# A change to a kernel

A Trainium2 kernel in raw Bass for eight cores. Each change is traced through the code before it is run; then its result is given, and at the end why.

## The inputs

From the reference program:

~~~python
kernel_name = 'mk_sandwich_d1_jaxref_1024_b5df21'
~~~

The reference program's inputs, by name, type and shape, before any split over the cores:

~~~text
L0_attn_x: float32 [4, 4096, 1024]
L0_attn_w_qkv: float32 [3072, 1024]
L0_attn_b_qkv: float32 [3072]
L0_attn_w_out: float32 [1024, 1024]
L0_attn_b_out: float32 [1024]
L0_attn_omega: float32 [2, 16, 64, 32]
L0_attn_quad_nodes: float32 [2]
L0_attn_quad_weights: float32 [2]
L0_ffn_rail_maker: float32 [4, 64, 16, 16]
L0_ffn_rail_up_proj: float32 [4, 64, 64, 16]
L0_ffn_w_cproj: float32 [1024, 16384]
~~~

## The kernel

This version passes the check below. Parts that the changes do not touch are left out, as marked.

~~~python
import numpy as np
from collections import Counter
from contextlib import ExitStack
import concourse.bass as bass
import concourse.mybir as mybir
from concourse.bass_utils import run_bass_kernel_spmd
F32 = mybir.dt.float32
BF16 = mybir.dt.bfloat16
AF = mybir.ActivationFunctionType
ALU = mybir.AluOpType
AP = bass.AP
B, T, DM = 4, 4096, 1024
NOWN = 2048
DB = 8
EPS = 1e-5
E20 = float(np.exp(np.float32(20.0)))
EM20 = float(np.exp(np.float32(-20.0)))
INV_SQRT32 = float(np.float32(1.0) / np.float32(np.sqrt(np.float32(32.0))))
NSCALE = float(2.0 ** 20)
LN_NS_HALF = float(10.0 * np.log(2.0))
NB, NC = 16, 8
NT = 16
NG = 16
STR = [(g, tb) for tb in range(4) for g in range(2)] + [(g, tb) for g in range(2, NG) for tb in range(4)]
NSTR = len(STR)
NA = 6
SEMS = (
    "din", "deye", "dcst", "dcs2", "dwk0", "dwk1", "dwv0", "dwv1", "dwq", "dwo", "drt", "dbf", "dlo",
    "dxl0", "dxl1", "dao0", "dao1", "dai0", "dai1", "dxt0", "dxt1", "dx10", "dx11", "dl3",
    "dwc0", "dwc1", "dlt", "dxr0", "dxr1", "dxr2", "dxr3", "dout",
    "v_sv", "a_sv", "v_ini", "a_hi", "v_lo", "v_cst", "v_st1", "a_rs1", "v_lnx", "p_tx", "v_tx", "a_tx",
    "p_k", "a_zk", "a_sqk", "p_nk", "v_nk", "a_rnk", "p_mk", "v_znk", "a_fk", "v_fk",
    "p_tk", "v_tk", "p_q", "a_zq", "a_sqq", "p_nq", "v_nq", "a_rnq", "p_bq", "v_znq", "p_mq",
    "a_fq", "v_fq", "p_v", "a_v", "p_S", "a_S", "p_ks", "v_ks", "p_x", "v_A", "p_c", "v_ctx",
    "p_tc", "v_tc", "p_o", "a_o", "v_sh", "v_s2", "a_r2", "v_x1", "v_s3", "a_r3", "v_lt",
    "p_tl", "a_tl", "p_rb", "v_rb", "p_ra", "a_ge", "p_cp", "v_oa", "v_sm", "a_rf", "v_nmf",
    "a_ap", "v_fin",
)
HEADS = ((0, 6), (6, 12), (12, 16))
def p_order(b):
    if b < 0:
        return []
    if b == 0:
        return ([("TX", 0, 0), ("TX", 0, 1)] + [("K", 0, i) for i in range(4)]
                + [("TX", 1, 0), ("TX", 1, 1)] + [("K", 1, i) for i in range(4)]
# ... lines 46 to 120 left out
P_USE = [u for b in range(-1, NB + 1) for u in p_order(b)]
F_USE = [u for b in range(NB + 1) for u in f_order(b)]
P_BANK = {u: i % 3 for i, u in enumerate(P_USE)}
F_BANK = {u: i % 2 for i, u in enumerate(F_USE)}
def v_count(b, j):
    if b < 2:
        return 4 * (j // 2) + 2 * b + j % 2 + 1
    return 4 * b + j + 1
def nk_count(b, h):
    return 2 * b + h + 1 if b < NC else NC + b + 1
def build_nc():
    nc = bass.Bass("TRN2", target_bir_lowering=False)
    def dram_in(name, shape):
        return nc.dram_tensor(name, list(shape), F32, kind="ExternalInput")
# ... lines 135 to 145 left out
    wcT = dram_in("wcT", (16384, DM))
# ... lines 147 to 152 left out
    y_out = nc.dram_tensor("y_out", [NOWN, DM], F32, kind="ExternalOutput")
    x1_dr = nc.dram_tensor("x1_dr", [NOWN, DM], F32)
    ao_dr = nc.dram_tensor("ao_dr", [NOWN, DM], F32)
    ln3_dr = nc.dram_tensor("ln3_dr", [4 * 128, DM], BF16)
    es = ExitStack()
    with es:
        def sb(n, shp, dt):
            return es.enter_context(nc.sbuf_tensor(n, list(shp), dt))
# ... lines 161 to 176 left out
        cst_b = sb("cst_b", (128, 3), F32)
        nc.const_aps.register(F32, EPS, cst_b[:, 0:1])
        nc.const_aps.register(F32, LN_NS_HALF, cst_b[:, 2:3])
        st6 = sb("st6", (128, 24), F32)
        mv1 = sb("mv1", (128, 4), F32)
        rs1 = sb("rs1", (128, 4), F32)
        st2 = sb("st2", (128, 12), F32)
        mv2 = sb("mv2", (128, 2 * NT), F32)
        mv3 = sb("mv3", (128, 4), F32)
        rs2 = sb("rs2", (128, 2 * NT), F32)
        rs3 = sb("rs3", (128, 4), F32)
        cm2 = sb("cm2", (128, NT), F32)
        smf = sb("smf", (128, 12), F32)
        rsf = sb("rsf", (128, 12), F32)
        kc_run = sb("kc_run", (128, 8), F32)
        dnm = sb("dnm", (128, 12), F32)
        nrmK = sb("nrmK", (128, 32), F32)
        rnK = sb("rnK", (128, 32), F32)
        es_rmt = ExitStack()
        rmt_bf = es_rmt.enter_context(nc.sbuf_tensor("rmt_bf", [16, 4096], BF16))
        es_rmt.close()
        xt = [sb("xt0", (128, DM), F32), sb("xt1", (128, DM), F32)]
        ai = [sb("ai0", (128, DM), F32), sb("ai1", (128, DM), F32)]
        lnt = [sb("lnt0", (128, DM), BF16), sb("lnt1", (128, DM), BF16)]
        S = {s: es.enter_context(nc.semaphore("sem_" + s)) for s in SEMS}
        with nc.psum_tensor("psS", [128, 512], F32) as psS, \
             nc.psum_tensor("psX", [128, 1024], F32) as psX, \
             nc.psum_tensor("psF0", [128, 512], F32) as psF0, \
             nc.psum_tensor("psF1", [128, 512], F32) as psF1, \
             nc.psum_tensor("psP0", [128, 512], F32) as psP0, \
             nc.psum_tensor("psP1", [128, 512], F32) as psP1, \
             nc.psum_tensor("psP2", [128, 512], F32) as psP2:
            psF, psP = [psF0, psF1], [psP0, psP1, psP2]
        with nc.psum_tensor("ps_below", [128, 5 * 512], F32), \
             nc.psum_tensor("psPt0", [128, 1024], BF16) as psPt0, \
             nc.psum_tensor("psPt1", [128, 1024], BF16) as psPt1, \
             nc.psum_tensor("psPt2", [128, 1024], BF16) as psPt2:
            psPt = [psPt0, psPt1, psPt2]
        psB = es.enter_context(nc.psum_tensor("psB", [128, 2048], F32))
        psZ = es.enter_context(nc.psum_tensor("psZ", [128, 2048], F32))
        es_attn = ExitStack()
        def sba(n, shp, dt):
            return es_attn.enter_context(nc.sbuf_tensor(n, list(shp), dt))
# ... lines 220 to 235 left out
        def sbo(n, shp, dt):
            return es_own.enter_context(nc.sbuf_tensor(n, list(shp), dt))
# ... lines 238 to 251 left out
        with nc.sbuf_tensor("rut_bf", [16, 16384], BF16) as rut_bf:
            pass
        with nc.sbuf_tensor("bvo_f", [1, 2 * DM], F32) as bvo_f, \
             nc.sbuf_tensor("bvo_lo", [1, 2 * DM], BF16) as bvo_lo:
# ... lines 256 to 259 left out
        wcb = [wc0, sb("wc1", (128, 8 * 1024), BF16)]
        l3 += [sb("l3_%d" % i, (128, 4 * 1024), BF16) for i in range(2, 4)]
        hb = [sb("h%d" % i, (128, 8 * 512), BF16) for i in range(3)]
        oacc = sb("oacc", (128, 16 * 1024), F32)
        x1t = [xt[0], ai[0], xt[1], ai[1]]
        def tensor_program(t):
            n = Counter()
            heldP, heldF = {}, {}
            def p_bank(use, freed, count):
                assert P_USE[n["P"]] == use
                n["P"] += 1
                k = P_BANK[use]
                if k in heldP:
                    t.wait_ge(S[heldP[k][0]], heldP[k][1])
                heldP[k] = (freed, count)
                return k
            def f_bank(use, freed, count):
                assert F_USE[n["F"]] == use
                n["F"] += 1
                k = F_BANK[use]
                if k in heldF:
                    t.wait_ge(S[heldF[k][0]], heldF[k][1])
                heldF[k] = (freed, count)
                return psF[k]
            def turn(bank, src):
                for db in range(DB):
                    m = t.transpose(psPt[bank][:, db * 128:(db + 1) * 128],
                                    src[:, db * 128:(db + 1) * 128], eye_bf[:, :])
                return m
            def tx(b, tt):
                freed = ("v_tx", 2 * b + tt + 1) if b <= NC else ("a_tx", 2 * (b - NC - 1) + tt + 1)
                k = p_bank(("TX", b, tt), *freed)
                t.wait_ge(S["v_lnx"], 2 * b + tt + 1)
                turn(k, lnx[tt]).then_inc(S["p_tx"], 1)
            def tk(a, c):
                k = p_bank(("TK", a, c), "v_tk", 2 * (a - NC) + c + 1)
                t.wait_ge(S["v_fk"], 2 * a + 2)
                turn(k, kT[a % 2][:, c * 1024:c * 1024 + 1024]).then_inc(S["p_tk"], 1)
            def tc(a, c):
                k = p_bank(("TC", a, c), "v_tc", 2 * (a - NC) + c + 1)
                t.wait_ge(S["v_ctx"], 6 * (a - NC) + 3 * c + 3)
                turn(k, ctx[c]).then_inc(S["p_tc"], 1)
            def tl(k):
                bank = p_bank(("TL", 0, k), "a_tl", k + 1)
                t.wait_ge(S["v_lt"], k + 1)
                turn(bank, lnt[k % 2]).then_inc(S["p_tl"], 1)
            def proj(k, w, b, i, jj):
                for db in range(DB):
                    c = db * 1024 + (2 * i + jj) * 128
                    m = t.matmul(psP[k][:, jj * 256:(jj + 1) * 256], w[:, c:c + 128],
                                 AP(xT[b % 2], db * 128, [[2048, 128], [1024, 2], [1, 128]]),
                                 start=(db == 0), stop=(db == DB - 1))
                return m
# ... lines 313 to 327 left out
            def proj_q(b, i, jj):
                if jj == 0:
                    p_bank(("Q", b, i), "a_zq", 4 * (b - NC) + i + 1)
                    if b == NC and i == 0:
                        t.wait_ge(S["dwq"], 16)
                m = proj(P_BANK["Q", b, i], wq_bf, b, i, jj)
                if jj:
                    m.then_inc(S["p_q"], 1)
# ... lines 336 to 352 left out
            def norm_k(b, h, halves):
                ps = f_bank(("NK", b, h), "v_nk", nk_count(b, h))
                t.wait_ge(S["a_sqk"], 2 * b + halves[-1] + 1)
                for hf in halves:
                    for tt in range(2):
                        for q in range(4):
                            sc, c = (4 * hf + q) * 256 + tt * 128, 16 * hf + 8 * tt + 2 * q
                            m = t.matmul(ps[:, c:c + 2], sq[:, sc:sc + 128], sel2_bf[:, :],
                                         start=True, stop=True)
                m.then_inc(S["p_nk"], 1)
            def om_k(b, u):
                h, tt = u // 2, u % 2
                ps = f_bank(("MK", b, u), "v_znk", 4 * b + u + 1)
                t.wait_ge(S["a_zk"], 4 * b + 2 * h + 2)
                for q in range(4):
                    jb = 4 * h + q
                    m = t.matmul(ps[:, q * 128:(q + 1) * 128],
                                 zK[:, jb * 256 + tt * 128:jb * 256 + tt * 128 + 128],
                                 omega_bf[:, jb * 128:(jb + 1) * 128], start=True, stop=True)
                m.then_inc(S["p_mk"], 1)
            def norm_q(b):
                ps = f_bank(("NQ", b, 0), "v_nq", b - NC + 1)
                t.wait_ge(S["a_sqq"], 2 * (b - NC) + 2)
                for jb in range(8):
                    g = jb % 4
                    m = t.matmul(ps[32 * g:32 * g + 32, 0:256], selN_bf[:, jb * 32:jb * 32 + 32],
                                 sq[:, jb * 256:(jb + 1) * 256], start=(jb < 4), stop=(jb >= 4),
                                 tile_position=(0, 32 * g), skip_group_check=True)
                m.then_inc(S["p_nq"], 1)
            def spread(ps, rn, i):
                for jj in range(2):
                    jb = 2 * i + jj
                    m = t.matmul(ps[:, jj * 256:(jj + 1) * 256], selT_bf[:, jb * 128:(jb + 1) * 128],
                                 rn[:, :], start=True, stop=True)
                return m
            def spread_q(a, i):
                ps = f_bank(("BQ", a, i), "v_znq", 4 * (a - NC) + i + 1)
                t.wait_ge(S["a_rnq"], a - NC + 1)
                spread(ps, rnQ, i).then_inc(S["p_bq"], 1)
            def om(ps, zn, i):
                for jj in range(2):
                    jb = 2 * i + jj
                    c = (i % 2) * 512 + jj * 256
                    m = t.matmul(ps[:, jj * 256:(jj + 1) * 256], omega_bf[:, jb * 128:(jb + 1) * 128],
                                 zn[:, c:c + 256], start=True, stop=True)
                return m
            def om_q(a, i):
                ps = f_bank(("MQ", a, i), "a_fq", 4 * (a - NC) + i + 1)
                t.wait_ge(S["v_znq"], 4 * (a - NC) + i + 1)
                om(ps, znQ, i).then_inc(S["p_mq"], 1)
# ... lines 403 to 417 left out
            def key_sums(a, c, chunks):
                n["ks"] += 1
                ps = f_bank(("KS", a, c), "v_ks", n["ks"])
                t.wait_ge(S["v_fk"], 2 * a + 2)
                for p in range(8):
                    for cc in chunks:
                        kc = cc * 1024 + p * 128
                        m = t.matmul(ps[:, p:p + 1], kT[a % 2][:, kc:kc + 128], onec[:, :],
                                     start=(cc == chunks[0]), stop=(cc == chunks[-1]))
                m.then_inc(S["p_ks"], 1)
# ... lines 428 to 443 left out
            def context(a, c, g):
                u = 6 * (a - NC) + 3 * c + g
                ps = psP[p_bank(("C", a, 3 * c + g), "v_ctx", u + 1)]
                t.wait_ge(S["v_A"], 4 * (a - NC) + 2 * c + (1 if g == 0 else 2))
                t.wait_ge(S["a_S"], 1 + 2 * (a - NC) + c)
                t.wait_ge(S["v_ks"], NC + 2 * (a - NC) + c)
# ... lines 450 to 475 left out
            def rails_build(r):
                if r:
                    t.wait_ge(S["v_rb"], r)
                else:
                    t.wait_ge(S["drt"], 32)
                for q in range(8):
                    for rg in range(4):
                        fc = (r * 8 + q) * 4 + rg
                        hr = (fc // 32) * 64 + 2 * (fc % 32)
                        m = t.matmul(psX[rg * 32:(rg + 1) * 32, q * 128:(q + 1) * 128],
# ... lines 486 to 488 left out
                                     skip_group_check=True)
                m.then_inc(S["p_rb"], 1)
            t.wait_ge(S["deye"], 16)
            tx(0, 0)
# ... lines 493 to 708 left out
            def rails_batch(k):
# ... lines 710 to 712 left out
                if k:
                    t.wait_ge(S["a_ge"], k)
                if st == 0:
                    t.wait_ge(S["dlt"], 16 * 4)
                t.wait_ge(S["a_tl"], n["tl"])
                for rg in range(4):
                    m = t.matmul(psZ[:, rg * 512:(rg + 1) * 512],
                                 railsM[rg * 32:(rg + 1) * 32, (c0 // 4) * 128:(c0 // 4) * 128 + 128],
                                 AP(l3[tb], rg * 32 * 4096 + ((c0 // 4) % 8) * 128,
                                    [[4096, 32], [1024, 4], [1, 128]]),
                                 start=True, stop=True, tile_position=(rg * 32, 0))
                m.then_inc(S["p_ra"], 1)
                n["ra"] += 1
            def late_tl(k):
                t.wait_ge(S["a_ge"], n["ra"])
                t.wait_ge(S["v_lt"], k + 1)
                turn(0, lnt[k % 2]).then_inc(S["p_tl"], 1)
                n["tl"] = k + 1
            def c_proj(T):
                st, tt = T // 4, T % 4
                grp = STR[st][0]
                if tt == 0:
                    t.wait_ge(S["dwc%d" % (grp % 2)], 16 * (grp // 2 + 1))
                if T >= 2:
                    t.wait_ge(S["v_oa"], T - 1)
                for cc in range(8):
                    if tt == 0 and cc % 4 == 0:
                        t.wait_ge(S["a_ge"], 2 * st + cc // 4 + 1)
                    for oh in range(2):
                        c = (T % 2) * 1024 + oh * 512
                        m = t.matmul(psB[:, c:c + 512],
                                     hb[st % 3][:, cc * 512 + tt * 128:cc * 512 + tt * 128 + 128],
                                     wcb[grp % 2][:, cc * 1024 + oh * 512:cc * 1024 + oh * 512 + 512],
                                     start=(cc == 0), stop=(cc == 7))
                m.then_inc(S["p_cp"], 1)
            t.wait_ge(S["a_o"], 4 * NC)
            t.wait_ge(S["v_A"], 4 * NC)
# ... lines 750 to 763 left out
        def vector_program(v):
            def stats(dst, src, slot):
                v.bn_stats(st6[:, 12 * slot:12 * slot + 6], src[:, 0:512])
                v.bn_stats(st6[:, 12 * slot + 6:12 * slot + 12], src[:, 512:1024])
                v.drain()
                return v.bn_aggr(dst, st6[:, 12 * slot:12 * slot + 12])
            def ln1_stats(b, tt):
                v.wait_ge(S["dxl%d" % tt], 16 * (b + 1))
                stats(mv1[:, 2 * tt:2 * tt + 2], xl[tt], tt).then_inc(S["v_st1"], 1)
            def ln1_apply(b, tt):
                v.wait_ge(S["a_rs1"], b + 1)
                if b:
                    v.wait_ge(S["p_tx"], 2 * (b - 1) + tt + 1)
                v.tensor_scalar(lnx[tt][:, :], xl[tt][:, :], mv1[:, 2 * tt:2 * tt + 1],
                                rs1[:, 2 + tt:3 + tt], op0=ALU.subtract,
                                op1=ALU.mult).then_inc(S["v_lnx"], 1)
            def tx(b, tt):
                v.wait_ge(S["p_tx"], 2 * b + tt + 1)
                if b >= 2:
                    v.wait_ge(S["p_v"], v_count(b - 2, 3))
                v.tensor_copy(xT[b % 2][:, tt * 1024:tt * 1024 + 1024],
                              psPt[P_BANK["TX", b, tt]][:, :]).then_inc(S["v_tx"], 1)
            def tk(a, c):
                v.wait_ge(S["p_tk"], 2 * (a - NC) + c + 1)
                if a > NC:
                    v.wait_ge(S["p_x"], 4 * (a - NC))
                v.tensor_copy(kf[:, c * 1024:c * 1024 + 1024],
                              psPt[P_BANK["TK", a, c]][:, :]).then_inc(S["v_tk"], 1)
            def tc(a, c):
                v.wait_ge(S["p_tc"], 2 * (a - NC) + c + 1)
                if a > NC:
                    v.wait_ge(S["p_o"], 4 * (a - 1 - NC) + 2 * c + 2)
                v.tensor_copy(ctxT[c][:, :], psPt[P_BANK["TC", a, c]][:, :]).then_inc(S["v_tc"], 1)
            def norm_k(b, h, halves):
                c = slice(16 * halves[0], 16 * halves[-1] + 16)
                v.wait_ge(S["p_nk"], nk_count(b, h))
                v.tensor_scalar(nrmK[:, c], psF[F_BANK["NK", b, h]][:, c],
                                1e-24, NSCALE, op0=ALU.max, op1=ALU.mult).then_inc(S["v_nk"], 1)
            def norm_q(b):
                v.wait_ge(S["p_nq"], b - NC + 1)
                v.tensor_scalar(nrmQ[:, :], psF[F_BANK["NQ", b, 0]][:, 0:256], 1e-24, NSCALE,
                                op0=ALU.max, op1=ALU.mult).then_inc(S["v_nq"], 1)
            def zn_k(b, u):
                h, tt = u // 2, u % 2
                v.wait_ge(S["p_mk"], 4 * b + u + 1)
                if tt == 0:
                    v.wait_ge(S["a_rnk"], nk_count(b, h))
                    if b or h:
                        v.wait_ge(S["a_fk"], 2 * b + h)
                v.tensor_tensor(AP(pk, tt * 512, [[1024, 128], [64, 8], [1, 64]]),
                                AP(psF[F_BANK["MK", b, u]], 0, [[512, 128], [64, 8], [1, 64]]),
                                AP(rnK, 16 * h + 8 * tt, [[32, 128], [1, 8], [0, 64]]),
                                op=ALU.mult).then_inc(S["v_znk"], 1)
            def zn_q(a, i):
                u = 4 * (a - NC) + i
                v.wait_ge(S["p_bq"], u + 1)
                if u >= 2:
                    v.wait_ge(S["p_mq"], u - 1)
                v.tensor_tensor(znQ[:, (i % 2) * 512:(i % 2) * 512 + 512], zQ[:, i * 512:i * 512 + 512],
                                psF[F_BANK["BQ", a, i]][:, :], op=ALU.mult).then_inc(S["v_znq"], 1)
            def feat_k(b, h):
                v.wait_ge(S["a_fk"], 2 * b + h + 1)
                if h == 0 and b >= 2:
                    v.wait_ge(S["p_S"], 2 * (b - 1))
                    v.wait_ge(S["p_ks"], b - 1 if b - 2 < NC else NC + 2 * (b - 1 - NC))
                v.tensor_scalar(eK[:, :], eK[:, :], E20, EM20, op0=ALU.min, op1=ALU.max)
                v.drain()
                v.tensor_tensor(AP(kT[b % 2], h * 512, [[2048, 128], [1024, 2], [1, 512]]),
                                AP(sK, 0, [[1024, 128], [512, 2], [1, 512]]),
                                AP(eK, 0, [[1024, 128], [512, 2], [1, 512]]),
                                op=ALU.mult).then_inc(S["v_fk"], 1)
            def feat_q(a, i):
                v.wait_ge(S["a_fq"], 4 * (a - NC) + i + 1)
                if a > NC and i == 0:
                    v.wait_ge(S["p_c"], 6 * (a - NC))
                e = eQ[:, (i % 2) * 512:(i % 2) * 512 + 512]
                s = sQ[:, (i % 2) * 512:(i % 2) * 512 + 512]
                v.tensor_scalar(e, e, E20, EM20, op0=ALU.min, op1=ALU.max)
                v.drain()
                v.tensor_tensor(qf[:, i * 512:i * 512 + 512], s, e,
                                op=ALU.mult).then_inc(S["v_fq"], 1)
            def key_sums(a, c, k):
                v.wait_ge(S["p_ks"], k)
                v.tensor_tensor(kc_run[:, :], kc_run[:, :], psF[F_BANK["KS", a, c]][:, 0:8], op=ALU.add)
                v.drain()
                v.tensor_copy(AP(S_sb, 64, [[1056, 64], [132, 8]]), kc_run[0:64, :])
                v.tensor_copy(AP(S_sb, 64 * 1056 + 130, [[1056, 64], [132, 8]]),
                              kc_run[64:128, :]).then_inc(S["v_ks"], 1)
            def mask(a, c, h):
                k = 4 * (a - NC) + 2 * c + h
                v.wait_ge(S["p_x"], k + 1)
                if k >= 2:
                    v.wait_ge(S["p_c"], 6 * (a - NC) + 3 * (c - 1) + (2 if h == 0 else 3))
                v.tensor_tensor(AP(Am, h * 1024, [[2048, 128], [128, 8], [1, 128]]),
                                AP(psX, 0, [[1024, 128], [128, 8], [1, 128]]),
                                AP(tri_bf, 0, [[128, 128], [0, 8], [1, 128]]),
                                op=ALU.mult).then_inc(S["v_A"], 1)
            def context(a, c, g):
                u = 6 * (a - NC) + 3 * c + g
# ... lines 863 to 872 left out
                v.tensor_tensor(AP(ctx[c], h0 * 64, [[DM, 128], [64, nh], [1, 64]]),
                                AP(ps, 0, [[512, 128], [65, nh], [1, 64]]),
                                AP(dnm, 6, [[12, 128], [1, nh], [0, 64]]),
                                op=ALU.mult).then_inc(S["v_ctx"], 1)
            def o_stats(a, j):
                hh, oh = 4 * (a - NC) + j, j % 2
                k = hh // 2
                v.wait_ge(S["a_o"], hh + 1)
                if oh == 0 and k:
                    v.drain()
                v.bn_stats(st2[:, 6 * oh:6 * oh + 6], ao[oh][:, :]).then_inc(S["v_sh"], 1)
                if oh:
                    v.drain()
                    v.bn_aggr(mv2[:, 2 * k:2 * k + 2], st2[:, 0:12]).then_inc(S["v_s2"], 1)
            def out_resid(k):
                r = k % 2
                v.wait_ge(S["a_r2"], k + 1)
                v.wait_ge(S["dai%d" % r], 16 * (k // 2 + 1))
                v.wait_ge(S["dxt%d" % r], 16 * (k // 2 + 1))
                v.scalar_tensor_tensor(xt[r][:, :], ai[r][:, :], rs2[:, NT + k:NT + k + 1], xt[r][:, :],
                                       op0=ALU.mult, op1=ALU.add).then_inc(S["v_x1"], 1)
                v.tensor_tensor(cm2[:, k:k + 1], mv2[:, 2 * k:2 * k + 1], rs2[:, NT + k:NT + k + 1],
                                op=ALU.mult)
            def out_stats(k):
                v.drain()
                stats(mv3[:, 2 * (k % 2):2 * (k % 2) + 2], xt[k % 2], k % 2).then_inc(S["v_s3"], 1)
            def out_norm(k):
                tt = k % 2
                v.wait_ge(S["a_r3"], k + 1)
                if k >= 2:
                    v.wait_ge(S["p_tl"], k - 1)
                v.tensor_scalar(lnt[tt][:, :], xt[k % 2][:, :], mv3[:, 2 * tt:2 * tt + 1],
                                rs3[:, 2 + tt:3 + tt], op0=ALU.subtract,
                                op1=ALU.mult).then_inc(S["v_lt"], 1)
            def rails_build(r):
                v.wait_ge(S["p_rb"], r + 1)
                v.tensor_tensor(AP(railsM, r * 1024, [[4096, 128], [128, 8], [1, 128]]),
                                AP(psX, 0, [[1024, 128], [128, 8], [1, 128]]),
                                AP(diagmask_bf, 0, [[128, 128], [0, 8], [1, 128]]),
                                op=ALU.mult).then_inc(S["v_rb"], 1)
            v.memset(small_f[:, 0:12], 1.0)
            v.memset(cst_b[:, 0:1], EPS)
# ... lines 915 to 936 left out
            v.tensor_tensor(bvo_lo[:, :], bvo_f[:, :], biasrows[0:1, :],
                            op=ALU.subtract).then_inc(S["v_lo"], 1)
            ln1_apply(1, 0)
            ln1_apply(1, 1)
# ... lines 941 to 943 left out
            v.tensor_scalar(svecs[:, 9:12], svecs[:, 6:9], cscale_sb[:, 0:1], None,
                            op0=ALU.mult).then_inc(S["v_cst"], 1)
            norm_k(0, 0, (0,))
            zn_k(0, 0)
# ... lines 948 to 1098 left out
            out_norm(6)
            out_norm(7)
            def add_x1(tile, h0, h1):
                r = tile % 4
                c = tile * 1024
                v.wait_ge(S["a_ap"], tile + 1 if tile < NT - 1 else tile + h0 // 512 + 1)
                v.wait_ge(S["dxr%d" % r], 16 * (tile // 4 + 1))
                v.tensor_tensor(oacc[:, c + h0:c + h1], oacc[:, c + h0:c + h1], x1t[r][:, h0:h1],
                                op=ALU.add).then_inc(S["v_fin"], 1)
            def last_bias(tile):
                r = tile % 4
                v.wait_ge(S["a_rf"], tile + 1)
                v.scalar_tensor_tensor(rsf[:, 8 + r:9 + r], smf[:, 4 + r:5 + r], rsf[:, 4 + r:5 + r],
                                       cm2[:, tile:tile + 1], op0=ALU.mult,
                                       op1=ALU.subtract).then_inc(S["v_nmf"], 1)
            for T in range(NSTR * 4):
                grp, tb = STR[T // 4]
                tile = 4 * tb + T % 4
                acc = oacc[:, tile * 1024:(tile + 1) * 1024]
                part = psB[:, (T % 2) * 1024:(T % 2) * 1024 + 1024]
                if grp == NG - 1:
                    r = tile % 4
                    if tile >= 1:
                        last_bias(tile - 1)
                    v.wait_ge(S["p_cp"], T + 1)
                    v.scalar_tensor_tensor(acc, acc, 1.0, part, op0=ALU.mult, op1=ALU.add,
                                           accum_out=smf[:, r:r + 1]).then_inc(S["v_oa"], 1)
                    v.drain()
                    v.tensor_scalar(smf[:, 4 + r:5 + r], smf[:, r:r + 1], -1.0 / DM, None,
                                    op0=ALU.mult).then_inc(S["v_sm"], 1)
                    if tile >= 1:
                        add_x1(tile - 1, 0, 1024)
                    continue
                v.wait_ge(S["p_cp"], T + 1)
                if grp == 0:
                    if T == 0:
                        v.wait_ge(S["dao0"], 16 * NT)
                        v.wait_ge(S["dao1"], 16 * NT)
                    v.tensor_copy(acc, part).then_inc(S["v_oa"], 1)
                else:
                    v.tensor_tensor(acc, acc, part, op=ALU.add).then_inc(S["v_oa"], 1)
                k = NA + 2 + 2 * (T // 4)
                if T % 4 == 0 and NA + 2 < k <= NT:
                    out_norm(k - 2)
                    out_norm(k - 1)
                if k < NT:
                    if T % 4 == 1:
                        out_resid(k)
                    elif T % 4 == 2:
                        out_stats(k)
                        out_resid(k + 1)
# ... lines 1150 to 1154 left out
        def scalar_program(a_):
            a = a_
            def rstd(ready, count, var, tmp, out, done, eps=EPS):
                a.wait_ge(S[ready], count)
                a.activation(tmp, var, AF.Ln, bias=EPS)
                a.drain()
                a.activation(out, tmp, AF.Exp, scale=-0.5).then_inc(S[done], 1)
            def ln1_rstd(b):
                rstd("v_st1", 2 * b + 2, AP(mv1, 1, [[4, 128], [2, 2]]), rs1[:, 0:2], rs1[:, 2:4], "a_rs1")
            def evict(z, ps, i, col):
                for jj in range(2):
                    c = i * 512 + jj * 256
                    m = a.activation(z[:, c:c + 256], ps[:, jj * 256:jj * 256 + 256], AF.Identity,
                                     bias=bqkv_sb[:, col + 2 * i + jj:col + 1 + 2 * i + jj])
                return m
            def tx(b, tt):
                a.wait_ge(S["p_tx"], 2 * b + tt + 1)
                a.wait_ge(S["p_q" if b - 2 >= NC else "p_v"], 4 * (b - 2 - NC) + 4 if b - 2 >= NC else 4 * (b - 2) + 4)
                a.copy(xT[b % 2][:, tt * 1024:tt * 1024 + 1024],
                       psPt[P_BANK["TX", b, tt]][:, :]).then_inc(S["a_tx"], 1)
            def evict_k(b, i):
                a.wait_ge(S["p_k"], 4 * b + i + 1)
                if b:
                    a.wait_ge(S["p_mk"], 4 * (b - 1) + 2 * (i // 2) + 2)
                evict(zK, psP[P_BANK["K", b, i]], i, 8).then_inc(S["a_zk"], 1)
            def evict_q(b, i):
                a.wait_ge(S["p_q"], 4 * (b - NC) + i + 1)
                if b > NC:
                    a.wait_ge(S["v_znq"], 4 * (b - NC - 1) + i + 1)
                evict(zQ, psP[P_BANK["Q", b, i]], i, 0).then_inc(S["a_zq"], 1)
            def square_k(b, j):
                a.drain()
                if b > NC:
                    a.wait_ge(S["p_nq"], b - NC)
                elif b:
                    a.wait_ge(S["p_nk"], nk_count(b - 1, j))
                a.activation(sq[:, j * 1024:j * 1024 + 1024], zK[:, j * 1024:j * 1024 + 1024],
                             AF.Square).then_inc(S["a_sqk"], 1)
            def square_q(b, j):
                a.drain()
                a.wait_ge(S["p_nk"], nk_count(b, 0))
                a.activation(sq[:, j * 1024:j * 1024 + 1024], zQ[:, j * 1024:j * 1024 + 1024],
                             AF.Square).then_inc(S["a_sqq"], 1)
            def inv_k(b, h, halves):
                c = slice(16 * halves[0], 16 * halves[-1] + 16)
                a.wait_ge(S["v_nk"], nk_count(b, h))
                a.activation(nrmK[:, c], nrmK[:, c], AF.Ln)
                a.drain()
                a.activation(rnK[:, c], nrmK[:, c], AF.Exp, scale=-0.5,
                             bias=cst_b[:, 2:3]).then_inc(S["a_rnk"], 1)
            def inv_q(b):
                a.wait_ge(S["v_nq"], b - NC + 1)
                a.activation(nrmQ[:, :], nrmQ[:, :], AF.Ln)
                a.drain()
                a.activation(rnQ[:, :], nrmQ[:, :], AF.Exp, scale=-0.5,
                             bias=cst_b[:, 2:3]).then_inc(S["a_rnq"], 1)
            def feat_k(b, h):
                a.wait_ge(S["v_znk"], 4 * b + 2 * h + 2)
                if b or h:
                    a.wait_ge(S["v_fk"], 2 * b + h)
                w = 9 if b < NC else 6
                for r in range(2):
                    e, q, x = (AP(y, 32 * r, [[1024, 128], [64, 16], [1, 32]]) for y in (eK, sK, pk))
                    a.activation(e, x, AF.Exp, bias=svecs[:, 4 + r:5 + r], scale=svecs[:, 1 + r:2 + r])
                    m = a.activation(q, x, AF.Square, scale=svecs[:, w + 1 + r:w + 2 + r])
                m.then_inc(S["a_fk"], 1)
            def feat_q(q, i):
                u = 4 * (q - NC) + i
                r = slice((i % 2) * 512, (i % 2) * 512 + 512)
                a.wait_ge(S["p_mq"], u + 1)
                if u >= 2:
                    a.wait_ge(S["v_fq"], u - 1)
                ps = psF[F_BANK["MQ", q, i]]
                a.activation(eQ[:, r], ps[:, :], AF.Exp, bias=svecs[:, 3:4], scale=svecs[:, 0:1])
                a.activation(sQ[:, r], ps[:, :], AF.Square,
                             scale=svecs[:, 6:7]).then_inc(S["a_fq"], 1)
            def evict_v(b, j):
                oh, tt = j // 2, j % 2
                a.wait_ge(S["p_v"], v_count(b, j))
                a.copy(AP(va[b % 2], tt * 1056 + oh * 528, [[2 * 1056, 128], [66, 8], [1, 64]]),
                       AP(psP[P_BANK["V", b, j]], 0, [[512, 128], [64, 8], [1, 64]])
                       ).then_inc(S["a_v"], 1)
            def state(count):
                a.wait_ge(S["p_S"], count)
                a.copy(AP(S_sb, 0, [[1056, 64], [132, 8], [1, 64]]),
                       AP(psS, 0, [[512, 64], [64, 8], [1, 64]]))
                a.copy(AP(S_sb, 64 * 1056 + 66, [[1056, 64], [132, 8], [1, 64]]),
                       AP(psS, 64 * 512, [[512, 64], [64, 8], [1, 64]])).then_inc(S["a_S"], 1)
            def evict_o(q, j):
                hh, oh = 4 * (q - NC) + j, j % 2
                a.wait_ge(S["p_o"], hh + 1)
                if hh >= 2:
                    a.wait_ge(S["v_sh"], hh - 1)
                    a.wait_ge(S["dao%d" % oh], 16 * (hh // 2))
                a.copy(ao[oh][:, :], psP[P_BANK["O", q, j]][:, :]).then_inc(S["a_o"], 1)
            def rstd2(k):
                rstd("v_s2", k + 1, mv2[:, 2 * k + 1:2 * k + 2], rs2[:, k:k + 1],
                     rs2[:, NT + k:NT + k + 1], "a_r2")
            def rstd3(k):
                tt = k % 2
                rstd("v_s3", k + 1, mv3[:, 2 * tt + 1:2 * tt + 2], rs3[:, tt:tt + 1],
                     rs3[:, 2 + tt:3 + tt], "a_r3")
            def rstd3_two(k):
                a.wait_ge(S["v_s3"], k + 2)
                a.activation(rs3[:, 0:2], AP(mv3, 1, [[4, 128], [2, 2]]), AF.Ln, bias=EPS)
                a.drain()
                a.activation(rs3[:, 2:4], rs3[:, 0:2], AF.Exp, scale=-0.5).then_inc(S["a_r3"], 2)
            def tl(k):
                a.wait_ge(S["p_tl"], k + 1)
                if k < 4:
                    if k:
                        a.wait_ge(S["dl3"], 16 * k)
                    a.copy(stg[:, :], psPt[P_BANK["TL", 0, k]][:, :]).then_inc(S["a_tl"], 1)
                else:
                    bank = P_BANK["TL", 0, k] if k < NA else 0
                    if k == 4:
                        a.wait_ge(S["p_v"], 4 * NB)
                    a.copy(l3[k // 4][:, (k % 4) * 1024:(k % 4) * 1024 + 1024],
                           psPt[bank][:, :]).then_inc(S["a_tl"], 1)
            def gelu(k):
                st, b = k // 2, k % 2
                a.wait_ge(S["p_ra"], k + 1)
                if st >= 3:
                    a.wait_ge(S["p_cp"], 4 * (st - 2))
                a.activation(hb[st % 3][:, b * 2048:b * 2048 + 1024], psZ[:, 0:1024], AF.Gelu)
                a.activation(hb[st % 3][:, b * 2048 + 1024:(b + 1) * 2048], psZ[:, 1024:2048],
                             AF.Gelu).then_inc(S["a_ge"], 1)
            a.wait_ge(S["v_ini"], 1)
            a.activation(small_f[:, 9:12], small_f[:, 0:3], AF.Ln)
            ln1_rstd(0)
            a.wait_ge(S["dbf"], 16)
            a.copy(biasrows[0:1, :], bvo_f[:, :]).then_inc(S["a_hi"], 1)
            ln1_rstd(1)
            evict_k(0, 0)
# ... lines 1289 to 1296 left out
            a.activation(small_f[:, 0:3], small_f[:, 3:6], AF.Exp,
                         scale=0.25).then_inc(S["a_sv"], 1)
            evict_k(0, 2)
            evict_k(0, 3)
# ... lines 1301 to 1409 left out
            evict_o(q, 0)
            evict_o(q, 1)
            rstd2(2 * (q - NC))
            rstd3_two(6)
            evict_o(q, 2)
            evict_o(q, 3)
            rstd2(NT - 1)
            gelu(0)
            gelu(1)
            def last_rstd(tile):
                r = tile % 4
                a.wait_ge(S["v_sm"], tile + 1)
                a.activation(lnt[tile % 2][:, :], oacc[:, tile * 1024:(tile + 1) * 1024], AF.Square,
                             bias=smf[:, 4 + r:5 + r], accum_out=smf[:, 8 + r:9 + r])
                a.drain()
                a.activation(rsf[:, r:r + 1], smf[:, 8 + r:9 + r], AF.Ln, bias=EPS, scale=1.0 / DM)
                a.drain()
                a.activation(rsf[:, 4 + r:5 + r], rsf[:, r:r + 1], AF.Exp,
                             scale=-0.5).then_inc(S["a_rf"], 1)
            def last_apply(tile, h0, h1):
                r = tile % 4
                acc = oacc[:, tile * 1024 + h0:tile * 1024 + h1]
                a.wait_ge(S["v_nmf"], tile + 1)
                a.activation(acc, acc, AF.Identity, bias=rsf[:, 8 + r:9 + r],
                             scale=rsf[:, 4 + r:5 + r]).then_inc(S["a_ap"], 1)
            for T in range(NSTR * 4):
                if T % 2 == 0 and T // 2 + 2 < 2 * NSTR:
                    gelu(T // 2 + 2)
                if T % 2 and T < 2 * (NT - NA):
                    tl(NA + T // 2)
                if T % 4 == 3 and NA + 2 + T // 2 < NT:
                    rstd3_two(NA + 2 + 2 * (T // 4))
                if T >= NSTR * 4 - NT:
                    tile = T % 16
                    if tile >= 1:
                        last_apply(tile - 1, 0, 1024)
                    last_rstd(tile)
            last_apply(NT - 1, 0, 512)
            last_apply(NT - 1, 512, 1024)
        def tok(dr, k):
            return AP(dr, k * 128 * DM, [[DM, 128], [1, DM]])
        def sync_program(s):
            for tt in range(2):
                s.dma_start(xl[tt][:, :], tok(x_carry, tt)).then_inc(S["dxl%d" % tt], 16)
            for sbuf, dr in ((qnw_sb, qnw_col), (bqkv_sb, bqkv_c), (cscale_sb, cscale)):
                s.dma_start(sbuf[:, :], dr[:, :]).then_inc(S["din"], 16)
            def x_load(b, tt):
                if b:
                    s.wait_ge(S["v_lnx"], 2 * (b - 1) + tt + 1)
                src = tok(x_carry, 2 * b + tt) if b < NC else tok(x_own, 2 * (b - NC) + tt)
                s.dma_start(xl[tt][:, :], src).then_inc(S["dxl%d" % tt], 16)
            def spill(a, j):
                hh, oh = 4 * (a - NC) + j, j % 2
                s.wait_ge(S["a_o"], hh + 1)
                s.dma_start(AP(ao_dr, (hh // 2) * 128 * DM + oh * 512, [[DM, 128], [1, 512]]),
                            ao[oh][:, :]).then_inc(S["dao%d" % oh], 16)
# ... lines 1466 to 1484 left out
            for k in range(4):
                s.dma_start(l3[0][:, k * 1024:k * 1024 + 1024], tok(ln3_dr, k)).then_inc(S["dlt"], 16)
            for j in range(4):
                spill(NB - 1, j)
# ... lines 1489 to 1493 left out
            for k in range(NT):
                s.wait_ge(S["v_fin"], k + 1)
                if k == NT - 1:
                    s.dma_start(AP(y_out, k * 128 * DM, [[DM, 128], [1, 512]]),
                                oacc[:, k * 1024:k * 1024 + 512]).then_inc(S["dout"], 16)
                    s.wait_ge(S["v_fin"], k + 2)
                    s.dma_start(AP(y_out, k * 128 * DM + 512, [[DM, 128], [1, 512]]),
                                oacc[:, k * 1024 + 512:k * 1024 + 1024]).then_inc(S["dout"], 16)
                    continue
                s.dma_start(tok(y_out, k), oacc[:, k * 1024:(k + 1) * 1024]).then_inc(S["dout"], 16)
                if k + 4 < NT:
                    s.dma_start(x1t[k % 4][:, :], tok(x1_dr, k + 4)).then_inc(S["dxr%d" % (k % 4)], 16)
            s.wait_ge(S["dout"], 16 * (NT + 1))
        def gpsimd_program(g):
            def wpart(w, col, db0, ndb):
                return (AP(w, db0 * 1024, [[DB * 1024, 128], [1024, ndb], [1, 1024]]),
                        AP(wqkvT, db0 * 128 * 3072 + col, [[3072, 128], [128 * 3072, ndb], [1, 1024]]))
# ... lines 1511 to 1524 left out
            g.wait_ge(S["dlo"], 16)
            g.dma_start(rmt_bf[:, :], rmt[:, :]).then_inc(S["drt"], 16)
            g.dma_start(rut_bf[:, :], rut[:, :]).then_inc(S["drt"], 16)
            dst, src = wpart(wq_bf, 0, 0, 8)
            g.dma_start(dst, src).then_inc(S["dwq"], 16)
            g.dma_start(AP(wout_bf, 0, [[DB * 1024, 128], [1024, 8], [1, 1024]]),
                        AP(woutT, 0, [[1024, 128], [128 * 1024, 8], [1, 1024]])
                        ).then_inc(S["dwo"], 16)
            def wc_load(grp):
                g.dma_start(AP(wcb[grp % 2], 0, [[8 * 1024, 128], [1024, 8], [1, 1024]]),
                            AP(wcT, grp * 1024 * 1024, [[1024, 128], [128 * 1024, 8], [1, 1024]])
                            ).then_inc(S["dwc%d" % (grp % 2)], 16)
            def tile_in(k):
                r = k % 2
                if k >= 2:
                    g.wait_ge(S["v_x1"], k - 1)
                g.wait_ge(S["dao0"], 16 * (k + 1))
                g.wait_ge(S["dao1"], 16 * (k + 1))
                g.dma_start(ai[r][:, :], tok(ao_dr, k)).then_inc(S["dai%d" % r], 16)
                if k >= 2:
                    g.wait_ge(S["dx1%d" % r], 16 * (k // 2))
                    g.wait_ge(S["v_lt"], k - 1)
                g.dma_start(xt[r][:, :], tok(x_own, k)).then_inc(S["dxt%d" % r], 16)
            def tile_out(k):
                g.wait_ge(S["v_x1"], k + 1)
                g.dma_start(tok(x1_dr, k), xt[k % 2][:, :]).then_inc(S["dx1%d" % (k % 2)], 16)
            def turned_out(k):
                g.wait_ge(S["a_tl"], k + 1)
                g.dma_start(tok(ln3_dr, k), stg[:, :]).then_inc(S["dl3"], 16)
            g.wait_ge(S["v_rb"], 4)
            tile_in(0)
            tile_in(1)
# ... lines 1557 to 1573 left out
            for grp in range(2, NG):
                g.wait_ge(S["p_cp"], 4 * (STR.index((grp - 2, 3)) + 1))
                wc_load(grp)
        with nc.Block() as blk:
# ... lines 1578 to 1583 left out
_NC_CACHE = {}
def _get_nc():
    if "nc" not in _NC_CACHE:
        _NC_CACHE["nc"] = build_nc()
    return _NC_CACHE["nc"]
# ... lines 1589 to 1614 left out
    wcT = np.ascontiguousarray(np.asarray(L0_ffn_w_cproj, np.float32).T)
# ... lines 1616 to 1665 left out
~~~

## The check

Each version is built for the chip and then run in the instruction-level simulator with its race detector on. The run must end, and the outputs must be finite and agree with the reference within bounds. A version can fail by a data race, a semaphore race, a deadlock, NaN or inf, wrong values, a read of memory that it has not written, or a refusal by the build. The simulator fills memory that was never written with NaN and refuses most reads of bytes that still belong to an earlier tile.

## Change 1, to the kernel above

~~~diff
--- before.py
+++ after.py
@@ -21,19 +21,22 @@
 NB, NC = 16, 8
 NT = 16
 NG = 16
-STR = [(g, tb) for tb in range(4) for g in range(2)] + [(g, tb) for g in range(2, NG) for tb in range(4)]
+STR = ([(g, tb) for tb in range(4) for g in range(2)]
+       + [(g, tb) for g in range(2, NG - 2) for tb in range(4)]
+       + [(g, tb) for tb in range(4) for g in range(NG - 2, NG)])
 NSTR = len(STR)
+LAST = NSTR - 1
 NA = 6
 SEMS = (
     "din", "deye", "dcst", "dcs2", "dwk0", "dwk1", "dwv0", "dwv1", "dwq", "dwo", "drt", "dbf", "dlo",
     "dxl0", "dxl1", "dao0", "dao1", "dai0", "dai1", "dxt0", "dxt1", "dx10", "dx11", "dl3",
-    "dwc0", "dwc1", "dlt", "dxr0", "dxr1", "dxr2", "dxr3", "dout",
+    "dwc00", "dwc01", "dwc10", "dwc11", "dlt", "dxr0", "dxr1", "dxr2", "dxr3", "dout",
     "v_sv", "a_sv", "v_ini", "a_hi", "v_lo", "v_cst", "v_st1", "a_rs1", "v_lnx", "p_tx", "v_tx", "a_tx",
     "p_k", "a_zk", "a_sqk", "p_nk", "v_nk", "a_rnk", "p_mk", "v_znk", "a_fk", "v_fk",
     "p_tk", "v_tk", "p_q", "a_zq", "a_sqq", "p_nq", "v_nq", "a_rnq", "p_bq", "v_znq", "p_mq",
     "a_fq", "v_fq", "p_v", "a_v", "p_S", "a_S", "p_ks", "v_ks", "p_x", "v_A", "p_c", "v_ctx",
     "p_tc", "v_tc", "p_o", "a_o", "v_sh", "v_s2", "a_r2", "v_x1", "v_s3", "a_r3", "v_lt",
-    "p_tl", "a_tl", "p_rb", "v_rb", "p_ra", "a_ge", "p_cp", "v_oa", "v_sm", "a_rf", "v_nmf",
+    "p_tl", "a_tl", "p_rb", "v_rb", "p_ra", "a_g1", "a_ge", "p_cp", "v_oa", "v_sf", "v_sm", "a_rf", "v_nmf",
     "a_ap", "v_fin",
 )
 HEADS = ((0, 6), (6, 12), (12, 16))
@@ -186,6 +189,7 @@
         rs2 = sb("rs2", (128, 2 * NT), F32)
         rs3 = sb("rs3", (128, 4), F32)
         cm2 = sb("cm2", (128, NT), F32)
+        mvf = sb("mvf", (128, 8), F32)
         smf = sb("smf", (128, 12), F32)
         rsf = sb("rsf", (128, 12), F32)
         kc_run = sb("kc_run", (128, 8), F32)
@@ -724,19 +728,18 @@
                 m.then_inc(S["p_ra"], 1)
                 n["ra"] += 1
             def late_tl(k):
-                t.wait_ge(S["a_ge"], n["ra"])
+                t.wait_ge(S["a_g1"], n["ra"])
                 t.wait_ge(S["v_lt"], k + 1)
                 turn(0, lnt[k % 2]).then_inc(S["p_tl"], 1)
                 n["tl"] = k + 1
             def c_proj(T):
                 st, tt = T // 4, T % 4
                 grp = STR[st][0]
-                if tt == 0:
-                    t.wait_ge(S["dwc%d" % (grp % 2)], 16 * (grp // 2 + 1))
                 if T >= 2:
                     t.wait_ge(S["v_oa"], T - 1)
                 for cc in range(8):
                     if tt == 0 and cc % 4 == 0:
+                        t.wait_ge(S["dwc%d%d" % (grp % 2, cc // 4)], 16 * (grp // 2 + 1))
                         t.wait_ge(S["a_ge"], 2 * st + cc // 4 + 1)
                     for oh in range(2):
                         c = (T % 2) * 1024 + oh * 512
@@ -1105,9 +1108,20 @@
                 v.wait_ge(S["dxr%d" % r], 16 * (tile // 4 + 1))
                 v.tensor_tensor(oacc[:, c + h0:c + h1], oacc[:, c + h0:c + h1], x1t[r][:, h0:h1],
                                 op=ALU.add).then_inc(S["v_fin"], 1)
+            def last_stats(tile):
+                r = tile % 4
+                v.drain()
+                stats(mvf[:, 2 * r:2 * r + 2], oacc[:, tile * 1024:(tile + 1) * 1024],
+                      tile % 2).then_inc(S["v_sf"], 1)
+            def last_bias4(tb):
+                v.wait_ge(S["a_rf"], tb + 1)
+                v.tensor_tensor(smf[:, 0:4], AP(mvf, 0, [[8, 128], [2, 4]]), rsf[:, 4:8], op=ALU.mult)
+                v.drain()
+                v.scalar_tensor_tensor(rsf[:, 8:12], smf[:, 0:4], -1.0, cm2[:, 4 * tb:4 * tb + 4],
+                                       op0=ALU.mult, op1=ALU.subtract).then_inc(S["v_nmf"], 4)
             def last_bias(tile):
                 r = tile % 4
-                v.wait_ge(S["a_rf"], tile + 1)
+                v.wait_ge(S["a_rf"], 3 + r + 1)
                 v.scalar_tensor_tensor(rsf[:, 8 + r:9 + r], smf[:, 4 + r:5 + r], rsf[:, 4 + r:5 + r],
                                        cm2[:, tile:tile + 1], op0=ALU.mult,
                                        op1=ALU.subtract).then_inc(S["v_nmf"], 1)
@@ -1116,9 +1130,9 @@
                 tile = 4 * tb + T % 4
                 acc = oacc[:, tile * 1024:(tile + 1) * 1024]
                 part = psB[:, (T % 2) * 1024:(T % 2) * 1024 + 1024]
-                if grp == NG - 1:
+                if T // 4 == LAST:
                     r = tile % 4
-                    if tile >= 1:
+                    if r:
                         last_bias(tile - 1)
                     v.wait_ge(S["p_cp"], T + 1)
                     v.scalar_tensor_tensor(acc, acc, 1.0, part, op0=ALU.mult, op1=ALU.add,
@@ -1126,8 +1140,7 @@
                     v.drain()
                     v.tensor_scalar(smf[:, 4 + r:5 + r], smf[:, r:r + 1], -1.0 / DM, None,
                                     op0=ALU.mult).then_inc(S["v_sm"], 1)
-                    if tile >= 1:
-                        add_x1(tile - 1, 0, 1024)
+                    add_x1(tile - 1, 0, 1024)
                     continue
                 v.wait_ge(S["p_cp"], T + 1)
                 if grp == 0:
@@ -1137,6 +1150,13 @@
                     v.tensor_copy(acc, part).then_inc(S["v_oa"], 1)
                 else:
                     v.tensor_tensor(acc, acc, part, op=ALU.add).then_inc(S["v_oa"], 1)
+                if grp == NG - 1:
+                    last_stats(tile)
+                if grp == NG - 2 and tb:
+                    if T % 4 == 0:
+                        last_bias4(tb - 1)
+                    else:
+                        add_x1(tile - 5, 0, 1024)
                 k = NA + 2 + 2 * (T // 4)
                 if T % 4 == 0 and NA + 2 < k <= NT:
                     out_norm(k - 2)
@@ -1276,7 +1296,7 @@
                 a.wait_ge(S["p_ra"], k + 1)
                 if st >= 3:
                     a.wait_ge(S["p_cp"], 4 * (st - 2))
-                a.activation(hb[st % 3][:, b * 2048:b * 2048 + 1024], psZ[:, 0:1024], AF.Gelu)
+                a.activation(hb[st % 3][:, b * 2048:b * 2048 + 1024], psZ[:, 0:1024], AF.Gelu).then_inc(S["a_g1"], 1)
                 a.activation(hb[st % 3][:, b * 2048 + 1024:(b + 1) * 2048], psZ[:, 1024:2048],
                              AF.Gelu).then_inc(S["a_ge"], 1)
             a.wait_ge(S["v_ini"], 1)
@@ -1416,6 +1436,11 @@
             rstd2(NT - 1)
             gelu(0)
             gelu(1)
+            def last_rstd4(tb):
+                a.wait_ge(S["v_sf"], 4 * tb + 4)
+                a.activation(rsf[:, 0:4], AP(mvf, 1, [[8, 128], [2, 4]]), AF.Ln, bias=EPS)
+                a.drain()
+                a.activation(rsf[:, 4:8], rsf[:, 0:4], AF.Exp, scale=-0.5).then_inc(S["a_rf"], 1)
             def last_rstd(tile):
                 r = tile % 4
                 a.wait_ge(S["v_sm"], tile + 1)
@@ -1439,9 +1464,14 @@
                     tl(NA + T // 2)
                 if T % 4 == 3 and NA + 2 + T // 2 < NT:
                     rstd3_two(NA + 2 + 2 * (T // 4))
-                if T >= NSTR * 4 - NT:
-                    tile = T % 16
-                    if tile >= 1:
+                grp, tb = STR[T // 4]
+                if grp == NG - 2 and tb:
+                    if T % 4 == 0:
+                        last_rstd4(tb - 1)
+                    last_apply(4 * tb - 4 + T % 4, 0, 1024)
+                if T // 4 == LAST:
+                    tile = 4 * tb + T % 4
+                    if T % 4:
                         last_apply(tile - 1, 0, 1024)
                     last_rstd(tile)
             last_apply(NT - 1, 0, 512)
@@ -1531,9 +1561,11 @@
                         AP(woutT, 0, [[1024, 128], [128 * 1024, 8], [1, 1024]])
                         ).then_inc(S["dwo"], 16)
             def wc_load(grp):
-                g.dma_start(AP(wcb[grp % 2], 0, [[8 * 1024, 128], [1024, 8], [1, 1024]]),
-                            AP(wcT, grp * 1024 * 1024, [[1024, 128], [128 * 1024, 8], [1, 1024]])
-                            ).then_inc(S["dwc%d" % (grp % 2)], 16)
+                for h in range(2):
+                    g.dma_start(AP(wcb[grp % 2], h * 4096, [[8 * 1024, 128], [1024, 4], [1, 1024]]),
+                                AP(wcT, (2 * grp + h) * 512 * 1024,
+                                   [[1024, 128], [128 * 1024, 4], [1, 1024]])
+                                ).then_inc(S["dwc%d%d" % (grp % 2, h)], 16)
             def tile_in(k):
                 r = k % 2
                 if k >= 2:
~~~

### Trace

1. The hunks in order.
 - `STR` is reordered so that groups 14 and 15 alternate per `tb`; `LAST = NSTR - 1`.
 - `SEMS`: `dwc0/dwc1` become four names; `a_g1` and `v_sf` are new.
 - `mvf` (128, 8) F32 is new, 32 bytes per partition.
 - `late_tl` waits on `a_g1` instead of `a_ge`; `c_proj` waits on half loads.
 - Vector: `last_stats`, `last_bias4`, a new count in `last_bias`, a branch on `LAST`, and new calls in groups 14 and 15. These touch `mvf`, `smf`, `rsf`, `st6`, `oacc`, `v_sf`, `v_nmf`, `v_fin`.
 - Scalar: `gelu` increments `a_g1`; `last_rstd4` is new; the calls to `last_apply` move.
 - Gpsimd: `wc_load` becomes two DMAs.

2. `STR` by hand. Entries 0 to 7 are as before, 8 to 55 are groups 2 to 13, and 56 to 63 are (14,0), (15,0), (14,1), (15,1), (14,2), (15,2), (14,3), (15,3). That is 64 entries and `LAST` is 63. Each group still visits every `tb` once, so every accumulation is complete. Is a weight buffer overwritten too early? Group 14 waits for `STR.index((12,3))` and group 15 for (13,3), the last users of each buffer. Both are loaded before entry 56 needs them, and nothing reloads them.

3. Half loads. Half h writes columns `h * 4096` onward, four blocks of 1024, from row `grp*1024 + h*512` of `wcT`. `c_proj` reads `cc * 1024`, so cc 0 to 3 lie in half 0. The wait `16 * (grp // 2 + 1)` at cc 0 and cc 4 counts one DMA per group on each of the four semaphores. The next group of a parity is issued only after `p_cp` covers the previous one, so no two loads share a semaphore in flight. The first calls of `wc_load` are in left-out lines.

4. Does `late_tl` overwrite psZ columns still being read? `ps_below` takes five banks, so `psPt0` is bank 5. `psB` takes banks 0 to 3 and `psZ` banks 4 to 7. The first Gelu reads `psZ[:, 0:1024]`, banks 4 and 5, and carries `a_g1`. The second reads banks 6 and 7 only. The Trainium skill's PSUM page puts a collision at one bank and quadrant, so transposes into bank 5 beside a read of banks 6 and 7 are clear. The next `rails_batch` still waits `a_ge >= k` and `a_tl >= n["tl"]`. This closes.

5. `last_stats` runs at entries 57, 59, 61 (tiles 0 to 3, 4 to 7, 8 to 11). `v.drain()` precedes the read of the accumulated row, and `stats` drains before `bn_aggr`. Slots of `st6` alternate. `v_sf` reaches 4, 8, 12; `last_rstd4(tb)` waits `4 * tb + 4`. Its view of `mvf` starts at 1 with step 2, the four variances. Is `mvf` rewritten while scalar reads it? At entry 59 vector has already passed `last_bias4(0)`, which waits `a_rf >= 1`, after scalar's Ln. This closes.

6. `a_rf` counts 1, 2, 3 from `last_rstd4`, then 4 to 7 from `last_rstd`. `last_bias(12)` waits 3+0+1 = 4, and tile 15 waits 7. `v_nmf` gains 4 per `last_bias4`, reaching 12, then one each. `last_apply` runs tiles 0 to 3 at entry 58, 4 to 7 at 60, 8 to 11 at 62, then 12 onward. Every count `tile + 1` is met. The `rsf[:, 8:12]` columns are rewritten at entry 60. Has scalar finished tile 3 by then? `last_bias4(1)` waits `a_rf >= 2`, and that increment follows the tile 3 apply and a drain on scalar, so this closes too.

7. Sign of the bias: `smf[0:4] * -1.0 - cm2` with smf = mean times rstd. The old form used a negated mean times rstd minus cm2, which is the same value. `v.drain()` separates the two vector operations. Correct.

8. `add_x1` and `v_fin`. The new call is
 `if T % 4 == 0: last_bias4(tb - 1)` / `else: add_x1(tile - 5, 0, 1024)`.
 Entry 58, tb 1: tiles 5, 6, 7 call `add_x1` for 0, 1, 2. Entry 60, tb 2: tile 8 takes only the `last_bias4(1)` arm; tiles 9, 10, 11 call it for 4, 5, 6. Entry 62: tile 12 takes only `last_bias4(2)`; tiles 13, 14, 15 call it for 8, 9, 10. `LAST`: tiles 12 to 15 call it for 11, 12, 13, 14.
 Which tiles are absent? 3 and 7. Index 3 would be `tile - 5` at tile 8, and 7 at tile 12, but both fall in the arm without the call. Tile 11 is picked up because `LAST` calls `add_x1(tile - 1, ...)` without a condition.

9. Does another printed line add tiles 3 and 7? Groups 15 with tb below 3 call only `last_stats`. The lines after the loop are left out, but the diff does not alter them. The old loop made 15 increments (tiles 0 to 14) and sync's last wait is `k + 2` = 17 with k = 15, so the tail supplies the remaining two, in line with the halves that `h0 // 512` handles. The new loop makes 9 + 4 = 13, and with the tail `v_fin` ends at 15.

10. Sync with these counts. `v_fin` in order is tiles 0, 1, 2, 4, 5, 6, 8, 9, 10, 11, 12, 13, 14, 15a, 15b. At k = 3 the wait for 4 is met by tile 4, so tile 3 is stored without its residual. Does a reload starve earlier? The load of tile 8 follows `v_fin` 5 (tile 5 added), tile 11 follows 8 (tile 9 added), tile 15 follows 12 (tile 13 added). Each is available before its add. k = 14 needs 15, which the tail meets. k = 15 needs 16, and no increment remains. Sync never reaches `dout`.

11. Is anything raced before that? At k = 3 sync loads tile 7 into `x1t[3]` although no add ever waited for tile 3's load on `dxr3`. The Trainium skill's DMA page says that two DMAs on one queue are not ordered, so issue on sync alone does not order two writes of one buffer. At k = 7 the load of tile 11 likewise follows tile 7's load with no add having waited for that one on `dxr3`. Whether the detector flags that pair is less certain than the missing count. `add_x1(11)` waits 48, which needs all three loads, so its read is protected.

12. Ranking. The starved wait for `v_fin >= 16` holds on every schedule. The loads into `x1t[3]` come earlier in time but are only a possible report. Wrong rows for tiles 3 and 7 would appear only if the run ended. The forecast is a hang in sync's output loop, with a data race as the second candidate.

Verdict before the run: it deadlocks (chance of passing: 2 in 100).

### Result

The version deadlocked.

~~~text
DeadlockException: Deadlock detected!
simulate(): machine quiescent with 5 timeline(s) still parked — deadlock:
  Core 0: ACT waits for DVE, DVE waits for ACT.
  Core 0: ACT is stuck at I-16436 (EventSemaphore, just before kernel.py:1447): sem_v_sm (Sem200) is 1 and must be >= 13. DVE I-14337 (TensorScalarPtr, kernel.py:1141) would add 1, but comes 5 instructions after I-14332, where DVE is stuck; 2 more instructions would add to it. What has yet to be added would bring it only to 4.
  Core 0: DVE is stuck at I-14332 (EventSemaphore, just before kernel.py:1125): sem_a_rf (Sem201) is 3 and must be >= 4. ACT I-16441 (Activation, kernel.py:1452) would add 1, but comes 5 instructions after I-16436, where ACT is stuck; 3 more instructions would add to it.
  Core 0: PE is stuck at I-11807 (EventSemaphore, just before kernel.py:746): sem_v_oa (Sem198) is 253 and must be >= 254. DVE I-14335 (TensorScalarPtr, kernel.py:1138) would add 1, but comes 3 instructions after I-14332, where DVE is stuck; 2 more instructions would add to it.
  Core 0: SP is stuck at I-16647 (EventSemaphore, just before kernel.py:1533): sem_v_fin (Sem204) is 10 and must be >= 11. DVE I-14340 (TensorTensor, kernel.py:1109) would add 1, but comes 8 instructions after I-14332, where DVE is stuck; 4 more instructions would add to it.
  ... the rest is left out
~~~

## Trying a fix

ACT, in `last_rstd(12)`, needs `v_sm` >= 13 but it is 1. DVE is stuck in `last_bias(12)` on `a_rf` >= 4, at 3. ACT's `a_rf` increment follows its own wait. The change moved the only `v_sm` increments under `T // 4 == LAST`: four, for tiles 12 to 15, so the message's ceiling is 4. `last_rstd` kept `tile + 1` although `last_bias` was recounted. It must wait for `r + 1`; recounting there keeps the batched rows. SP's line shows the miss of steps 8 to 10: `v_fin` is 10, and 1 + 4 increments remain, giving 15 against the last wait, `k + 2` = 17. Tiles 3 and 7 need their `add_x1` in the `T % 4 == 0` turns at tiles 8 and 12, in tile order, as sync stores and reloads by count. Tile 4 has none to add.

~~~diff
--- before.py
+++ after.py
@@ -1156,5 +1156,5 @@
                     if T % 4 == 0:
                         last_bias4(tb - 1)
-                    else:
+                    if tile >= 5:
                         add_x1(tile - 5, 0, 1024)
                 k = NA + 2 + 2 * (T // 4)
@@ -1444,5 +1444,5 @@
             def last_rstd(tile):
                 r = tile % 4
-                a.wait_ge(S["v_sm"], tile + 1)
+                a.wait_ge(S["v_sm"], r + 1)
                 a.activation(lnt[tile % 2][:, :], oacc[:, tile * 1024:(tile + 1) * 1024], AF.Square,
                              bias=smf[:, 4 + r:5 + r], accum_out=smf[:, 8 + r:9 + r])
~~~

`v_sm` 1 to 4 now meets `last_rstd` 12 to 15, and `a_rf` reaches 7. `v_fin` gets 11 adds in group 14 and 4 in `LAST`, all in tile order, and the tail's two make 17. `add_x1(3)` and `add_x1(7)` wait for `a_ap` 4 and 8, given before scalar's next `last_rstd4`, so no new cycle arises. A race or wrong value that the deadlock hid in the last tiles, or in left-out lines, remains the main risk. Chance of passing: 88 in 100.

The patched version passed the check.

The pass bears out both hunks together; neither was run alone, nor the patched version on a chip. The patch cures both faults and keeps the batched rows and half loads, giving up no part of the change. The tail's two increments lie in left-out lines, though the first message's remaining count agrees. `add_x1(tile - 5, 0, 1024)` could also stand before `last_bias4(tb - 1)`, since `a_ap` 4 and 8 do not depend on that call.

## Why change 1 failed

A wait of the form `tile + 1` is a true count only while the increments for tiles 0 to `tile` add up to one per tile, whether they come singly or in a batch. Before the change all 16 tiles of group 15 took the branch that increments `v_sm`, which protected the untouched line in `last_rstd`.

The second rule is for `v_fin`: sync takes `k + 1` to mean that tile k was added. That needs one `add_x1` for each of tiles 0 to 14, in tile order, as the old loop gave, and then the two halves of tile 15.

A chip would hang too: the Trainium skill's page on debugging hangs lists unsatisfiable semaphore waits as a cause.

The trace in hindsight. The forecast of a deadlock was right, but by a wrong first cause: step 10's `v_fin` shortage, while the `v_sm` wait stops the run first.

Step 6: "then 4 to 7 from `last_rstd`" is false, for in this run `a_rf` stays 3. The step checked `v_nmf` and not `v_sm`, which step 1's list of what the hunks touch also leaves out. "Every count `tile + 1` is met" is false too: `v_nmf` stays at 12 and tile 12's 13 never comes.

Step 12: "a hang in sync's output loop" is false as the origin, since ACT and DVE block each other and SP only waits behind them. SP stops at the wait for 11 and never comes to the wait for 16 that the step names. Step 9's "`v_fin` ends at 15" and step 10's "needs 15, which the tail meets" are false for this run, in which `v_fin` stops at 10.

Step 2: "Both are loaded before entry 56 needs them" is false for group 15. Its load is issued only once `p_cp` shows entry 55 done, and entry 57 is its first user; the `dwc` waits in `c_proj` protect that use.

Step 8's missing tiles 3 and 7 are a real second fault, which the patched version mends. Step 9's tail rests on left-out lines, but the message's count of increments still to come agrees with it. Step 11's loads were not reported as a race before the stop, though SP had already passed k = 3 and k = 7; the patched version has the adds between the loads.

To carry over. When a branch that increments a semaphore is narrowed to fewer tiles, recount every remaining wait on that semaphore against the new total, including waits in lines the diff leaves alone.
